# A change to a kernel

A Trainium2 kernel in Tile for eight cores. Each change is traced through the code before it is run; then its result is given, and at the end why.

## The inputs

From the reference program:

~~~python
kernel_name = 'mk_xattn_ffn_d1_seqx_r4_360664'
~~~

The reference program's inputs, by name, type and shape, before any split over the cores:

~~~text
x: bfloat16 [4, 512, 512]
ctx_1024: bfloat16 [4, 512, 256]
L0_xattn_Wq: bfloat16 [512, 512]
L0_xattn_bq: bfloat16 [512]
L0_xattn_Wk: bfloat16 [256, 512]
L0_xattn_bk: bfloat16 [512]
L0_xattn_Wv: bfloat16 [256, 512]
L0_xattn_bv: bfloat16 [512]
L0_xattn_Wkv_dca: bfloat16 [256, 1024]
L0_xattn_bkv_dca: bfloat16 [1024]
L0_xattn_qn_w: bfloat16 [32]
L0_xattn_qn_b: bfloat16 [32]
L0_xattn_kn_w: bfloat16 [32]
L0_xattn_kn_b: bfloat16 [32]
L0_xattn_kn_dca_w: bfloat16 [32]
L0_xattn_kn_dca_b: bfloat16 [32]
L0_xattn_Wo: bfloat16 [512, 512]
L0_xattn_bo: bfloat16 [512]
L0_ffn_Wr: bfloat16 [512, 7]
L0_ffn_br: bfloat16 [7]
L0_ffn_gate_bias: bfloat16 [7]
L0_ffn_Wup: bfloat16 [7, 512, 512]
L0_ffn_bup: bfloat16 [7, 512]
L0_ffn_Wgate: bfloat16 [7, 512, 512]
L0_ffn_bgate: bfloat16 [7, 512]
L0_ffn_Wdown: bfloat16 [7, 512, 512]
L0_ffn_bdown: bfloat16 [7, 512]
L0_ffn_Wsu: bfloat16 [512, 512]
L0_ffn_bsu: bfloat16 [512]
L0_ffn_Wsg: bfloat16 [512, 512]
L0_ffn_bsg: bfloat16 [512]
L0_ffn_Wsd: bfloat16 [512, 512]
L0_ffn_bsd: bfloat16 [512]
~~~

## The kernel

This version passes the check below. Lines that stand in the diff are not repeated here, as marked.

~~~python
import numpy as np
import ml_dtypes
import concourse.bass as bass
from concourse.libnrt import PhysicalAddress, TRN2_NUM_CORES_PER_NODE, get_dma_mask_from_physical, logical_to_physical_core_id
import concourse.tile as tile
from concourse import mybir
BF = mybir.dt.bfloat16
F32 = mybir.dt.float32
AF = mybir.ActivationFunctionType
OP = mybir.AluOpType
AX = mybir.AxisListType
C_ID, C_CEN, C_B, C_EARLY, C_TRI, C_ONE, C_IOTA, C_MASK, C_END = 0, 128, 256, 320, 320, 448, 576, 704, 706
def input_shard_spec():
    return {
        "x": (("core_a", "core_b"), "hbm", None),
        "ctx_1024": (("core_a", "core_b"), None, None),
    }
def _consts():
    p = np.arange(128)
    t = np.zeros((128, C_END), np.float32)
    t[:, C_ID:C_ID + 128] = np.eye(128)
    same = (p[:, None] // 32) == (p[None, :] // 32)
# ... lines 23 to 29 stand in the diff
    t[:, C_MASK] = p < 112
    t[:, C_MASK + 1] = p >= 112
    e = np.zeros((16, 512), np.float32)
    for g in range(4):
        for m in range(128):
            e[4 * g + m // 32, g * 128 + m] = 1.0
    return t.astype(ml_dtypes.bfloat16), e.astype(ml_dtypes.bfloat16)
def kernel(tc, ins, outs):
    nc = tc.nc
    out = outs[0]
    cst_np, exp_np = _consts()
    cst_d = nc.inline_tensor(cst_np, name="cst_tab")
    exp_d = nc.inline_tensor(exp_np, name="exp_tab")
    W = {k: _ap(ins["L0_xattn_" + k]) for k in ("Wq", "bq", "Wk", "bk", "Wv", "bv", "Wkv_dca", "bkv_dca",
                                          "qn_w", "qn_b", "kn_w", "kn_dca_w", "Wo", "bo")}
    F = {k: _ap(ins["L0_ffn_" + k]) for k in ("Wr", "br", "gate_bias", "Wup", "bup", "Wgate", "bgate", "Wdown",
                                         "bdown", "Wsu", "bsu", "Wsg", "bsg", "Wsd", "bsd")}
    with (
        tc.sbuf_pool(name="wts", bufs=1) as wp,
        tc.sbuf_pool(name="acts", bufs=1) as ap,
        tc.sbuf_pool(name="work", bufs=3) as kp,
        tc.psum_pool(name="ps", bufs=1) as pp,
    ):
        pre = tc.sbuf_pool(name="pre", bufs=1)
        pq = pre.__enter__()
        def big(dt=F32):
            return pp.tile([128, 2, 512], dt, name="big", tag="big", bufs=2)
        def one(shape=(128, 512), dt=F32):
            return pp.tile(list(shape), dt, name="one", tag="one", bufs=4)
        nc.scalar.preload_act_table_set("natural_log_exp_and_others")
        wz = pq.tile([128, 512], BF, name="wz")
        nc.vector.memset(wz[:], 0.0)
        wps = one()
# ... lines 63 to 129 stand in the diff
        ones = cst2[:, C_ONE - C_EARLY:C_ONE - C_EARLY + 128]
        iota = cst2[:, C_IOTA - C_EARLY:C_IOTA - C_EARLY + 128]
        cmask = cst2[:, C_MASK - C_EARLY:C_MASK - C_EARLY + 2]
# ... lines 133 to 217 stand in the diff
        lnv = ap.tile([16, 768], F32, name="lnv")
        rstd = ap.tile([16, 768], BF, name="rstd")
        nc.scalar.activation(out=lnv[:, 0:512], in_=stk[0:16, :], func=AF.Ln, bias=eps[0:16, 1:2])
# ... lines 221 to 240 stand in the diff
        for t in range(5):
            ps = one()
            for k in range(2):
                if t < 4:
                    lhs = yt[:, k, t * 128:(t + 1) * 128] if t < 3 else ym3[:, k, :]
                    nc.tensor.matmul(ps[:], lhs, wkv_h[:, k, :, 1, :], start=(k == 0), stop=(k == 1))
# ... lines 247 to 268 stand in the diff
                for kt in range(4):
                    for j in range(2):
                        b = 32 * (2 * pr + j)
# ... lines 272 to 365 stand in the diff
                    nc.tensor.matmul(pu[:, i, :], wu[e][:, k, i * 128:(i + 1) * 128], xg[:, k, n0:n0 + nt],
# ... lines 367 to 392 stand in the diff
            selp = fp.tile([128, 2, 128], BF, name="selp")
            for t in range(2):
                nc.vector.tensor_scalar(out=sel[:, t, :], in0=iota, scalar1=posm[:, t, e - 1:e], scalar2=None,
                                        op0=OP.is_equal)
                nc.vector.tensor_scalar(out=selp[:, t, :], in0=iota, scalar1=posm[:, t, e - 1:e],
                                        scalar2=prob[:, t, e - 1:e], op0=OP.is_equal, op1=OP.mult)
            px = big()
            for k in range(4):
                for t in range(2):
                    nc.tensor.matmul(px[:, 0, k * 128:(k + 1) * 128], xn2[:, t, k * 128:(k + 1) * 128], sel[:, t, :],
                                     start=(t == 0), stop=(t == 1))
            xg = fp.tile([128, 4, 128], BF, name="xg")
            nc.scalar.copy(out=xg[:].rearrange("p k n -> p (k n)"), in_=px[:, 0, :])
            for t in range(2):
                nc.tensor.matmul(px[:, 1, t * 128:(t + 1) * 128], selp[:, t, :], ident, start=True, stop=True)
# ... lines 408 to 414 stand in the diff
            cs = slice(c * 256, (c + 1) * 256)
            acc = one((128, 2, 256))
            for t in range(2):
                nc.tensor.matmul(acc[:, t, :], probT[:, t * 128:(t + 1) * 128], bd[:, cs], start=(t == 0), stop=False,
                                 skip_group_check=True)
                for k in range(4):
                    nc.tensor.matmul(acc[:, t, :], gs[:, k, t * 128:(t + 1) * 128], wdn[0][:, k, cs], start=False,
                                     stop=False, skip_group_check=True)
            for e0 in range(1, 8, 2):
                es = [e for e in (e0, e0 + 1) if e < 8]
                pe = big()
                for i, e in enumerate(es):
                    for k in range(4):
                        nc.tensor.matmul(pe[:, 0, i * 256:(i + 1) * 256], gTs[e][:, k, :], wdn[e][:, k, cs],
                                         start=(k == 0), stop=(k == 3))
                eo = fp.tile([128, 512], BF, name="eo")
                n = 256 * len(es)
                if e0 % 4 == 1:
                    nc.scalar.copy(out=eo[:, 0:n], in_=pe[:, 0, 0:n])
                else:
                    nc.vector.tensor_copy(out=eo[:, 0:n], in_=pe[:, 0, 0:n])
                for i, e in enumerate(es):
                    for t in range(2):
                        nc.tensor.matmul(acc[:, t, :], selTs[e][:, t, :], eo[:, i * 256:(i + 1) * 256], start=False,
                                         stop=(e == 7), skip_group_check=True)
            nc.vector.tensor_tensor(out=mine[c][:], in0=acc[:], in1=x1[:, :, cs], op=OP.add)
        every = [fp.tile([128, 7, 512], BF, name=f"every{c}", bufs=1) for c in range(2)]
        for c in range(2):
            nc.gpsimd.memset(every[c][:], 0.0)
        with tc.collective(replica_groups=[list(range(8))], shared_outs=[e[:] for e in every], sems=2) as cc:
            for arm in tc.SwitchCoreId([mybir.EngineType.Pool]):
                rank, root, masks = routes(arm)
                if not rank:
                    cc.wait_entry_barrier(synchronizes=[])
                for c in range(2):
                    if rank:
                        cc.remote_dma(every[c][:, rank - 1, :], mine[c][:].rearrange("p t d -> p (t d)"),
                                      remote_sem=cc.sems[c], pid=root, routing_id=arm.pa.rid,
                                      dma_engine_mask=masks[rank])
                    else:
                        cc.wait_inc(cc.sems[c], sum(bin(m).count("1") for m in masks[1:]), acquire=[every[c][:]])
        orow = out.rearrange("b (hb t p) d -> p (b hb) t d", hb=2, t=2)
        for c in range(2):
            cs = slice(c * 256, (c + 1) * 256)
            nc.sync.dma_start(out=orow[:, 0, :, cs], in_=mine[c][:])
            nc.sync.dma_start(out=orow[:, 1:8, :, cs], in_=every[c][:].rearrange("p r (t d) -> p r t d", t=2))
        ffn.__exit__(None, None, None)
def routes(arm):
    phys = [logical_to_physical_core_id(lg, arm.node_id_4, trn_type="TRN2") for lg in range(TRN2_NUM_CORES_PER_NODE)]
    first = arm.logical - arm.logical % 8
    masks = [get_dma_mask_from_physical(phys[first + r], phys[first]) for r in range(8)]
    return arm.logical % 8, PhysicalAddress.from_phys(phys[first]).pnc, masks
def dep(tc, later, earlier, sync):
    tc.add_manual_dep(later.ins, earlier.ins.name,
                      mybir.DependencyInfo(mybir.DependencyClass.Sync if sync else mybir.DependencyClass.NoSync,
                                           mybir.DependencyReason.DATA), reason="order")
def x_rows(x):
    return x[0].rearrange("(t p) d -> p t d", p=128)
def _ap(h):
    return h[tuple(slice(None) for _ in h.shape)]
~~~

## The check

Each version is built for the chip and then run in the instruction-level simulator with its race detector on. The run must end, and the outputs must be finite and agree with the reference within bounds. A version can fail by a data race, a semaphore race, a deadlock, NaN or inf, wrong values, a read of memory that it has not written, or a refusal by the build. The simulator fills memory that was never written with NaN and refuses most reads of bytes that still belong to an earlier tile. Tile gives a tile its slot at its first write; tiles of one tag take their slots in the order in which the code first writes them, while other ready work may be reordered; a deadlock over slots is found when the kernel is built.

## Change 1, to the kernel above

~~~diff
--- before.py
+++ after.py
@@ -23,7 +23,7 @@
     t[:, C_CEN:C_CEN + 128] = np.eye(128) - same / 32.0
     t[:, C_TRI:C_TRI + 128] = p[:, None] <= p[None, :]
     t[:, C_ONE:C_ONE + 128] = 1.0
-    t[:, C_IOTA:C_IOTA + 128] = p[None, :]
+    t[:, C_IOTA:C_IOTA + 128] = p[None, :] + 1
     for g in range(4):
         for h in range(16):
             t[:, C_B + g * 16 + h] = ((p // 32 + 4 * g) == h) / 32.0
@@ -63,67 +63,77 @@
         for _ in range(10):
             nc.tensor.matmul(wps[:], wz[:, 0:128], wz[:], start=True, stop=True)
         x_sb = pq.tile([128, 2, 512], BF, name="x_sb")
-        nc.sync.dma_start(out=x_sb[:], in_=x_rows(ins["x"]))
+        y_sb = pq.tile([128, 4, 256], BF, name="y_sb")
         cst = wp.tile([128, C_EARLY], BF, name="cst")
-        nc.scalar.dma_start(out=cst[:], in_=cst_d[:, 0:C_EARLY])
-        y_sb = pq.tile([128, 4, 256], BF, name="y_sb")
-        nc.sync.dma_start(out=y_sb[:], in_=ins["ctx_1024"][0].rearrange("(k p) d -> p k d", p=128))
+        cst2 = wp.tile([128, C_END - C_EARLY], BF, name="cst2")
         wkv = wp.tile([128, 2, 1024], BF, name="wkv")
-        nc.scalar.dma_start(out=wkv[:, :, 0:512], in_=W["Wk"].rearrange("(k p) d -> p k d", p=128))
-        rows = wp.tile([24, 128], BF, name="rows")
-        for i, b in ((4, "bk"), (8, "bv")):
-            v = W[b].rearrange("(g hh two d) -> two g hh d", g=2, hh=4, two=2)
-            for two in range(2):
-                nc.gpsimd.dma_start(
-                    out=rows[i + 2 * two:i + 2 * two + 2, :].rearrange("g (hh d) -> g hh d", hh=4), in_=v[two])
-        nc.sync.dma_start(out=wkv[:, :, 512:1024], in_=W["Wv"].rearrange("(k p) d -> p k d", p=128))
         wd = wp.tile([128, 2, 1024], BF, name="wd")
-        nc.scalar.dma_start(out=wd[:, :, 0:512], in_=W["Wkv_dca"][:, 0:512].rearrange("(k p) d -> p k d", p=128))
         wq = wp.tile([128, 4, 512], BF, name="wq")
-        nc.sync.dma_start(out=wq[:], in_=W["Wq"].rearrange("(k p) d -> p k d", p=128))
-        nc.gpsimd.dma_start(out=rows[12:20, :], in_=W["bkv_dca"].rearrange("(g p) -> g p", p=128))
+        wo = wp.tile([128, 4, 512], BF, name="wo")
+        etab = wp.tile([16, 512], BF, name="etab")
+        vrow = wp.tile([16, 3, 32], BF, name="vrow")
+        rows = wp.tile([12, 128], BF, name="rows")
+        rows2 = wp.tile([9, 128], BF, name="rows2")
+        frows = wp.tile([64, 128], BF, name="frows")
+        bd = wp.tile([8, 512], BF, name="bd")
+        bo_row = wp.tile([1, 512], BF, name="bo_row")
+        wr = wp.tile([128, 4, 16], BF, name="wr")
+        rbr = wp.tile([2, 16], BF, name="rbr")
+        kt = lambda a: a.rearrange("(k p) d -> p k d", p=128)
+        bk_v = W["bk"].rearrange("(g hh two d) -> two g hh d", g=2, hh=4, two=2)
+        bv_v = W["bv"].rearrange("(g hh two d) -> two g hh d", g=2, hh=4, two=2)
+        nc.vector.memset(wr[:], 0.0)
+        nc.vector.memset(rbr[:], 0.0)
+        nc.vector.memset(rbr[0:1, 15:16], -3.0e38)
+        big_loads = []
+        def load(eng, out_ap, in_ap, behind=3):
+            d = eng.dma_start(out=out_ap, in_=in_ap)
+            if len(big_loads) >= behind:
+                dep(tc, d, big_loads[-behind], True)
+            big_loads.append(d)
+        load(nc.sync, y_sb[:], kt(ins["ctx_1024"][0]), 9)
+        load(nc.scalar, cst[:], cst_d[:, 0:C_EARLY], 9)
+        load(nc.sync, x_sb[:], x_rows(ins["x"]), 9)
+        for i in range(2):
+            nc.gpsimd.dma_start(out=rows[4 + 2 * i:6 + 2 * i, :].rearrange("g (hh d) -> g hh d", hh=4),
+                                in_=(bk_v, bv_v)[i][0])
+        nc.gpsimd.dma_start(out=rows[8:12, :], in_=W["bkv_dca"][0:512].rearrange("(g p) -> g p", p=128))
         nc.gpsimd.dma_start(out=rows[0:4, :], in_=W["bq"].rearrange("(g p) -> g p", p=128))
-        for i, b in ((20, "qn_w"), (21, "qn_b"), (22, "kn_w"), (23, "kn_dca_w")):
-            eng = nc.gpsimd if i < 22 else nc.sync
-            eng.dma_start(out=rows[i:i + 1, :].rearrange("a (r d) -> a r d", r=4),
-                          in_=W[b].unsqueeze(0).unsqueeze(0).to_broadcast([1, 4, 32]))
-        etab = wp.tile([16, 512], BF, name="etab")
+        load(nc.scalar, wkv[:, :, 0:512], kt(W["Wk"]), 9)
+        load(nc.sync, wkv[:, :, 512:1024], kt(W["Wv"]), 9)
+        load(nc.scalar, wd[:, :, 0:512], kt(W["Wkv_dca"][:, 0:512]), 9)
+        load(nc.sync, wq[:], kt(W["Wq"]), 4)
         nc.gpsimd.dma_start(out=etab[:], in_=exp_d[:, :])
-        nc.sync.dma_start(out=wd[:, :, 512:1024], in_=W["Wkv_dca"][:, 512:1024].rearrange("(k p) d -> p k d", p=128))
-        wo = wp.tile([128, 4, 512], BF, name="wo")
-        nc.sync.dma_start(out=wo[:], in_=W["Wo"].rearrange("(k p) d -> p k d", p=128))
-        cst2 = wp.tile([128, C_END - C_EARLY], BF, name="cst2")
-        nc.sync.dma_start(out=cst2[:], in_=cst_d[:, C_EARLY:C_END])
-        bo_bc = wp.tile([128, 512], BF, name="bo_bc")
-        nc.gpsimd.dma_start(out=bo_bc[:], in_=W["bo"].unsqueeze(0).to_broadcast([128, 512]))
-        rb = wp.tile([128, 16], BF, name="rb")
-        nc.gpsimd.dma_start(out=rb[:, 0:7], in_=F["br"].unsqueeze(0).to_broadcast([128, 7]))
-        nc.gpsimd.dma_start(out=rb[:, 8:15], in_=F["gate_bias"].unsqueeze(0).to_broadcast([128, 7]))
-        wr = wp.tile([128, 4, 8], BF, name="wr")
+        for i, b in enumerate(("kn_w", "kn_dca_w", "qn_w")):
+            nc.gpsimd.dma_start(out=vrow[:, i, :], in_=W[b].unsqueeze(0).to_broadcast([16, 32]))
+        nc.gpsimd.dma_start(out=rows2[8:9, :].rearrange("a (r d) -> a r d", r=4),
+                            in_=W["qn_b"].unsqueeze(0).unsqueeze(0).to_broadcast([1, 4, 32]))
+        load(nc.sync, wd[:, :, 512:1024], kt(W["Wkv_dca"][:, 512:1024]), 4)
+        load(nc.sync, cst2[:], cst_d[:, C_EARLY:C_END], 4)
+        load(nc.sync, wo[:], kt(W["Wo"]), 4)
+        for i, v in enumerate((bk_v, bv_v)):
+            nc.gpsimd.dma_start(out=rows2[2 * i:2 * i + 2, :].rearrange("g (hh d) -> g hh d", hh=4), in_=v[1])
+        nc.gpsimd.dma_start(out=rows2[4:8, :], in_=W["bkv_dca"][512:1024].rearrange("(g p) -> g p", p=128))
+        nc.gpsimd.dma_start(out=bo_row[:], in_=W["bo"].unsqueeze(0))
         nc.gpsimd.dma_start(out=wr[:, :, 0:7], in_=F["Wr"].rearrange("(k p) e -> p k e", p=128))
-        frows = wp.tile([64, 128], BF, name="frows")
+        for o, b in ((0, "br"), (8, "br")):
+            nc.gpsimd.dma_start(out=rbr[0:1, o:o + 7], in_=F[b].unsqueeze(0))
+        nc.gpsimd.dma_start(out=rbr[1:2, 8:15], in_=F["gate_bias"].unsqueeze(0))
         nc.gpsimd.dma_start(out=frows[0:28, :], in_=F["bup"].rearrange("e (g p) -> (e g) p", p=128))
         nc.gpsimd.dma_start(out=frows[28:32, :], in_=F["bsu"].rearrange("(g p) -> g p", p=128))
         nc.gpsimd.dma_start(out=frows[32:60, :], in_=F["bgate"].rearrange("e (g p) -> (e g) p", p=128))
         nc.gpsimd.dma_start(out=frows[60:64, :], in_=F["bsg"].rearrange("(g p) -> g p", p=128))
-        bd = wp.tile([8, 512], BF, name="bd")
         nc.gpsimd.dma_start(out=bd[0:7, :], in_=F["bdown"][:, :])
         nc.gpsimd.dma_start(out=bd[7:8, :], in_=F["bsd"].unsqueeze(0))
         wu, wg, wdn = [], [], []
         names = [("Wsu", "Wsg", "Wsd", None)] + [("Wup", "Wgate", "Wdown", e) for e in range(7)]
-        loads = []
         for cols in ((0, 1), (2,)):
             for nms in names:
                 e = nms[3]
                 for j in cols:
-                    lst = (wu, wg, wdn)[j]
                     t = wp.tile([128, 4, 512], BF, name=f"{nms[j]}{e}")
-                    src = F[nms[j]] if e is None else F[nms[j]][e]
-                    d = nc.sync.dma_start(out=t[:], in_=src.rearrange("(k p) d -> p k d", p=128))
-                    if len(loads) >= 2:
-                        dep(tc, d, loads[-2], True)
-                    loads.append(d)
-                    lst.append(t)
+                    load(nc.sync, t[:], kt(F[nms[j]] if e is None else F[nms[j]][e]))
+                    (wu, wg, wdn)[j].append(t)
         ident = cst[:, C_ID:C_ID + 128]
         cen = cst[:, C_CEN:C_CEN + 128]
         tri = cst2[:, C_TRI - C_EARLY:C_TRI - C_EARLY + 128]
@@ -133,85 +143,90 @@
         eps = wp.tile([128, 2], F32, name="eps")
         nc.vector.memset(eps[:, 0:1], 1e-5)
         nc.vector.memset(eps[:, 1:2], 1e-6)
+        ym3 = ap.tile([128, 2, 128], BF, name="ym3")
+        yd3 = ap.tile([128, 2, 128], BF, name="yd3")
+        nc.vector.memset(ym3[:], 0.0)
+        nc.vector.memset(yd3[:], 0.0)
+        prob = ap.tile([128, 2, 8], F32, name="prob")
+        pb = ap.tile([128, 2, 8], BF, name="pb")
+        nc.vector.memset(prob[:], 1.0)
+        nc.vector.memset(pb[:], 1.0)
+        v012 = ap.tile([128, 3, 16, 33], BF, name="v012")
+        v3 = ap.tile([128, 16, 66], BF, name="v3")
+        nc.vector.memset(v012[:, :, :, 32:33], 1.0)
         def ln_stats(src, eps_ap, out2):
             st = kp.tile([128, 6], F32, name="st")
             nc.vector.bn_stats(out=st[:], in_=src)
             nc.vector.bn_aggr(out=out2[:, 0:2], in_=st[:])
             nc.scalar.activation(out=out2[:, 2:3], in_=out2[:, 1:2], func=AF.Ln, bias=eps_ap)
             return nc.scalar.activation(out=out2[:, 3:4], in_=out2[:, 2:3], func=AF.Exp, scale=-0.5)
+        yt = ap.tile([128, 2, 512], BF, name="yt")
+        for k in range(2):
+            ps = one((128, 512), BF)
+            for t in range(4):
+                nc.tensor.transpose(ps[:, t * 128:(t + 1) * 128], y_sb[:, t, k * 128:(k + 1) * 128], ident)
+            nc.scalar.copy(out=yt[:, k, :], in_=ps[:])
         xnt = ap.tile([128, 4, 256], BF, name="xnt")
         for t in range(2):
             s4 = kp.tile([128, 4], F32, name="s4")
             ln_stats(x_sb[:, t, :], eps[:, 0:1], s4)
             xn = kp.tile([128, 512], BF, name="xn")
-            nc.vector.tensor_scalar(out=xn[:], in0=x_sb[:, t, :], scalar1=s4[:, 0:1], scalar2=s4[:, 3:4],
-                                    op0=OP.subtract, op1=OP.mult)
+            ap_ins = nc.vector.tensor_scalar(out=xn[:], in0=x_sb[:, t, :], scalar1=s4[:, 0:1], scalar2=s4[:, 3:4],
+                                             op0=OP.subtract, op1=OP.mult)
             ps = one((128, 4, 128), BF)
             for k in range(4):
                 nc.tensor.transpose(ps[:, k, :], xn[:, k * 128:(k + 1) * 128], ident)
-            if t == 0:
-                nc.vector.tensor_copy(out=xnt[:, :, t * 128:(t + 1) * 128], in_=ps[:])
-            else:
-                nc.scalar.copy(out=xnt[:, :, t * 128:(t + 1) * 128], in_=ps[:])
-        yt = ap.tile([128, 2, 512], BF, name="yt")
-        ym3 = ap.tile([128, 2, 128], BF, name="ym3")
-        yd3 = ap.tile([128, 2, 128], BF, name="yd3")
-        nc.gpsimd.memset(ym3[:], 0.0)
-        nc.gpsimd.memset(yd3[:], 0.0)
-        for k in range(2):
-            ps = one((128, 512), BF)
-            for t in range(4):
-                nc.tensor.transpose(ps[:, t * 128:(t + 1) * 128], y_sb[:, t, k * 128:(k + 1) * 128], ident)
-            if k == 0:
-                nc.scalar.copy(out=yt[:, k, :], in_=ps[:])
-            else:
-                nc.vector.tensor_copy(out=yt[:, k, :], in_=ps[:])
-        nc.gpsimd.tensor_copy(out=ym3[:, :, 0:112], in_=yt[:, :, 384:496])
-        nc.gpsimd.tensor_copy(out=yd3[:, :, 112:128], in_=yt[:, :, 496:512])
-        xb = ap.tile([128, 2, 512], F32, name="xb")
-        xb_ins = [nc.gpsimd.tensor_add(out=xb[:, t, :], in0=x_sb[:, t, :], in1=bo_bc[:]) for t in range(2)]
-        rt = wp.tile([128, 24], F32, name="rt")
-        ps = one((128, 24), BF)
-        nc.tensor.transpose(ps[:], rows[:], ident[0:24, 0:24])
+            nc.vector.tensor_copy(out=xnt[:, :, t * 128:(t + 1) * 128], in_=ps[:])
+        rt = wp.tile([128, 12], F32, name="rt")
+        ps = one((128, 12), BF)
+        nc.tensor.transpose(ps[:], rows[:], ident[0:12, 0:12])
         nc.vector.tensor_copy(out=rt[:], in_=ps[:])
-        bk_m = [rt[:, i:i + 1] for i in (4, 5, 8, 9)]
-        bvt = wp.tile([128, 4], F32, name="bvt")
-        nc.gpsimd.tensor_add(out=bvt[:, 0:2], in0=rt[:, 6:8], in1=rt[:, 16:18])
-        nc.gpsimd.tensor_add(out=bvt[:, 2:4], in0=rt[:, 10:12], in1=rt[:, 18:20])
+        bk_m = [rt[:, 4 + g:5 + g] for g in range(4)]
         wkv_h = wkv[:].rearrange("p k (h two d) -> p k h two d", two=2, d=32)
         wk = wp.tile([128, 2, 512], BF, name="wk")
-        for half in range(2):
-            nc.vector.tensor_copy(
-                out=wk[:, :, half * 256:(half + 1) * 256].rearrange("p k (h d) -> p k h d", d=32),
-                in_=wkv_h[:, :, half * 8:(half + 1) * 8, 0, :])
-        raw = [pq.tile([128, 768], BF, name=f"raw{g}") for g in range(4)]
+        with tc.issue_after(ap_ins.ins):
+            for half in range(2):
+                nc.vector.tensor_copy(
+                    out=wk[:, :, half * 256:(half + 1) * 256].rearrange("p k (h d) -> p k h d", d=32),
+                    in_=wkv_h[:, :, half * 8:(half + 1) * 8, 0, :])
+        et3 = wp.tile([16, 3, 512], BF, name="et3")
+        for i in range(3):
+            nc.gpsimd.tensor_mul(out=et3[:, i, :].rearrange("p (h d) -> p h d", d=32),
+                                 in0=etab[:].rearrange("p (h d) -> p h d", d=32),
+                                 in1=vrow[:, i, :].unsqueeze(1).to_broadcast([16, 16, 32]))
+        raw = pq.tile([128, 4, 768], BF, name="raw")
         cw = [pq.tile([128, 768], BF, name=f"cw{g}") for g in range(4)]
         sq = [pq.tile([128, 768], BF, name=f"sq{g}") for g in range(4)]
         qk = [ap.tile([128, 768], BF, name=f"qk{g}") for g in range(4)]
-        stk = one()
-        stq = one((128, 256))
+        psd = one((128, 4, 16))
+        for g in range(4):
+            for k in range(2):
+                nc.tensor.matmul(psd[:, g, :], wd[:, k, g * 128:(g + 1) * 128], yt[:, k, 496:512],
+                                 start=(k == 0), stop=(k == 1))
+        nc.vector.tensor_tensor(out=raw[:, :, 496:512], in0=psd[:],
+                                in1=rt[:, 8:12].unsqueeze(2).to_broadcast([128, 4, 16]), op=OP.add)
         for g in range(4):
             sl = slice(g * 128, (g + 1) * 128)
             ps = one()
             for k in range(2):
                 nc.tensor.matmul(ps[:, 0:496], wk[:, k, sl], yt[:, k, 0:496], start=(k == 0), stop=(k == 1))
-            for k in range(2):
-                nc.tensor.matmul(ps[:, 496:512], wd[:, k, sl], yt[:, k, 496:512], start=(k == 0), stop=(k == 1))
-            nc.scalar.activation(out=raw[g][:, 0:496], in_=ps[:, 0:496], func=AF.Identity, bias=bk_m[g])
-            nc.vector.tensor_scalar(out=raw[g][:, 496:512], in0=ps[:, 496:512], scalar1=rt[:, 12 + g:13 + g],
-                                    scalar2=None, op0=OP.add)
+            nc.scalar.activation(out=raw[:, g, 0:496], in_=ps[:, 0:496], func=AF.Identity, bias=bk_m[g])
             ps = one((128, 256))
             for k in range(4):
                 nc.tensor.matmul(ps[:], wq[:, k, sl], xnt[:, k, :], start=(k == 0), stop=(k == 3))
-            nc.vector.tensor_scalar(out=raw[g][:, 512:768], in0=ps[:], scalar1=rt[:, g:g + 1], scalar2=None,
-                                    op0=OP.add)
+            nc.scalar.activation(out=raw[:, g, 512:768], in_=ps[:], func=AF.Identity, bias=rt[:, g:g + 1])
+        stk = one()
+        stq = one((128, 256))
+        for g in range(4):
             psc = big()
-            nc.tensor.matmul(psc[:, 0, :], cen, raw[g][:, 0:512], start=True, stop=True)
-            nc.tensor.matmul(psc[:, 1, 0:256], cen, raw[g][:, 512:768], start=True, stop=True)
-            nc.scalar.copy(out=cw[g][:, 0:512], in_=psc[:, 0, :])
-            nc.vector.tensor_copy(out=cw[g][:, 512:768], in_=psc[:, 1, 0:256])
-            nc.gpsimd.tensor_mul(out=sq[g][:, 0:512], in0=cw[g][:, 0:512], in1=cw[g][:, 0:512])
-            nc.vector.tensor_mul(out=sq[g][:, 512:768], in0=cw[g][:, 512:768], in1=cw[g][:, 512:768])
+            psf = psc[:].rearrange("p a b -> p (a b)")
+            nc.tensor.matmul(psc[:, 0, :], cen, raw[:, g, 0:512], start=True, stop=True)
+            nc.tensor.matmul(psc[:, 1, 0:256], cen, raw[:, g, 512:768], start=True, stop=True)
+            if g % 2:
+                nc.scalar.copy(out=cw[g][:], in_=psf[:, 0:768])
+            else:
+                nc.vector.tensor_copy(out=cw[g][:], in_=psf[:, 0:768])
+            nc.vector.tensor_mul(out=sq[g][:], in0=cw[g][:], in1=cw[g][:])
             bsel = cst[:, C_B + g * 16:C_B + (g + 1) * 16]
             nc.tensor.matmul(stk[0:16, :], bsel, sq[g][:, 0:512], start=(g == 0), stop=(g == 3))
             nc.tensor.matmul(stq[0:16, :], bsel, sq[g][:, 512:768], start=(g == 0), stop=(g == 3))
@@ -221,20 +236,25 @@
         nc.scalar.activation(out=rstd[:, 0:512], in_=lnv[:, 0:512], func=AF.Exp, scale=-0.5)
         nc.scalar.activation(out=lnv[:, 512:768], in_=stq[0:16, :], func=AF.Ln, bias=eps[0:16, 1:2])
         nc.scalar.activation(out=rstd[:, 512:768], in_=lnv[:, 512:768], func=AF.Exp, scale=-0.5)
+        rt2 = wp.tile([128, 9], F32, name="rt2")
+        ps = one((128, 9), BF)
+        nc.tensor.transpose(ps[:], rows2[:], ident[0:9, 0:9])
+        nc.vector.tensor_copy(out=rt2[:], in_=ps[:])
+        bvt = wp.tile([128, 4], F32, name="bvt")
+        nc.gpsimd.tensor_add(out=bvt[:], in0=rt2[:, 0:4], in1=rt2[:, 4:8])
+        nc.gpsimd.tensor_copy(out=wr[:, :, 8:15], in_=wr[:, :, 0:7])
         def expand(g):
             sl = slice(g * 128, (g + 1) * 128)
             psc = big()
-            nc.tensor.matmul(psc[:, 0, :], etab[:, sl], rstd[:, 0:512], start=True, stop=True)
-            nc.tensor.matmul(psc[:, 1, 0:256], etab[:, sl], rstd[:, 512:768], start=True, stop=True)
             psf = psc[:].rearrange("p a b -> p (a b)")
-            for lo, hi, w in ((0, 496, 22), (496, 512, 23), (512, 768, 20)):
-                nc.vector.scalar_tensor_tensor(out=qk[g][:, lo:hi], in0=psf[:, lo:hi], scalar=rt[:, w:w + 1],
-                                               in1=cw[g][:, lo:hi], op0=OP.mult, op1=OP.mult)
-            nc.vector.tensor_scalar(out=qk[g][:, 512:768], in0=qk[g][:, 512:768], scalar1=rt[:, 21:22], scalar2=None,
+            nc.tensor.matmul(psf[:, 0:496], et3[:, 0, sl], rstd[:, 0:496], start=True, stop=True)
+            nc.tensor.matmul(psf[:, 496:512], et3[:, 1, sl], rstd[:, 496:512], start=True, stop=True)
+            nc.tensor.matmul(psf[:, 512:768], et3[:, 2, sl], rstd[:, 512:768], start=True, stop=True)
+            nc.vector.tensor_mul(out=qk[g][:], in0=psf[:, 0:768], in1=cw[g][:])
+            nc.vector.tensor_scalar(out=qk[g][:, 512:768], in0=qk[g][:, 512:768], scalar1=rt2[:, 8:9], scalar2=None,
                                     op0=OP.add)
-        v012 = ap.tile([128, 3, 16, 33], BF, name="v012")
-        v3 = ap.tile([128, 16, 66], BF, name="v3")
-        nc.gpsimd.memset(v012[:, :, :, 32:33], 1.0)
+        nc.gpsimd.tensor_copy(out=ym3[:, :, 0:112], in_=yt[:, :, 384:496])
+        nc.gpsimd.tensor_copy(out=yd3[:, :, 112:128], in_=yt[:, :, 496:512])
         nc.gpsimd.tensor_copy(out=v3[:, :, 32:33], in_=cmask[:, 0:1].unsqueeze(1).to_broadcast([128, 16, 1]))
         nc.gpsimd.tensor_copy(out=v3[:, :, 65:66], in_=cmask[:, 1:2].unsqueeze(1).to_broadcast([128, 16, 1]))
         expand(0)
@@ -247,22 +267,22 @@
                 else:
                     nc.tensor.matmul(ps[:], yd3[:, k, :], wd[:, k, 512:1024], start=(k == 0), stop=(k == 1))
             dst = v012[:, t, :, 0:32] if t < 3 else (v3[:, :, 0:32] if t == 3 else v3[:, :, 33:65])
-            src = ps[:].rearrange("p (h d) -> p h d", d=32)
-            nc.vector.tensor_copy(out=dst, in_=src)
+            nc.vector.tensor_copy(out=dst, in_=ps[:].rearrange("p (h d) -> p h d", d=32))
         for g in range(1, 4):
             expand(g)
         x1 = ap.tile([128, 2, 512], F32, name="x1")
         xn2 = ap.tile([128, 2, 512], BF, name="xn2")
         xt2 = ap.tile([128, 4, 256], BF, name="xt2")
         mask = ap.tile([128, 2, 8], BF, name="mask")
-        prob = ap.tile([128, 2, 8], F32, name="prob")
         probT = ap.tile([8, 256], BF, name="probT")
         posm = ap.tile([128, 2, 8], F32, name="posm")
         lall = ap.tile([128, 2, 4, 8], F32, name="lall")
-        rl = ap.tile([128, 2, 4, 8], F32, name="rl")
-        tms = {}
+        ctxt = ap.tile([128, 2, 4, 128], BF, name="ctxt")
+        pos, tms, pas = {}, {}, {}
         def attend(t, g):
-            po = one((128, 4, 66))
+            po = one((128, 392))
+            pos[t, g] = po
+            pov = po[:, 0:264].rearrange("p (h m d) -> p h m d", h=4, m=2)
             for pr in range(2):
                 s = big()
                 pt = kp.tile([128, 2, 512], BF, name="pt")
@@ -272,94 +292,75 @@
                         nc.tensor.matmul(s[:, j, kt * 128:(kt + 1) * 128],
                                          qk[g][b:b + 32, kt * 128:(kt + 1) * 128],
                                          qk[g][b:b + 32, 512 + t * 128:512 + (t + 1) * 128], start=True, stop=True)
-                last = nc.scalar.activation(out=pt[:], in_=s[:], func=AF.Exp, scale=float(32 ** -0.5))
+                nc.scalar.activation(out=pt[:], in_=s[:], func=AF.Exp, scale=float(32 ** -0.5))
                 for j in range(2):
                     hh = 2 * pr + j
                     h = 4 * g + hh
-                    nc.tensor.matmul(po[:, hh, :], pt[:, j, 384:512], v3[:, h, :], start=True, stop=False)
+                    nc.tensor.matmul(po[:, 66 * hh:66 * hh + 66], pt[:, j, 384:512], v3[:, h, :], start=True, stop=False)
                     for kt in range(3):
-                        nc.tensor.matmul(po[:, hh, 0:33], pt[:, j, kt * 128:(kt + 1) * 128], v012[:, kt, h, :],
-                                         start=False, stop=(kt == 2))
-            pov = po[:].rearrange("p h (m d) -> p h m d", m=2)
-            la = lall[:, t, g, :].rearrange("p (h m) -> p h m", m=2)
-            ra = rl[:, t, g, :].rearrange("p (h m) -> p h m", m=2)
-            nc.vector.tensor_copy(out=la.unsqueeze(3), in_=pov[:, :, :, 32:33])
-            nc.vector.reciprocal(out=ra, in_=la)
-            tm = kp.tile([128, 2, 4, 32], BF, name="tm", bufs=8)
+                        nc.tensor.matmul(po[:, 66 * hh:66 * hh + 33], pt[:, j, kt * 128:(kt + 1) * 128],
+                                         v012[:, kt, h, :], start=False, stop=(kt == 2))
+            rl = kp.tile([128, 4, 2], F32, name="rl")
+            nc.vector.reciprocal(out=rl[:].unsqueeze(3), in_=pov[:, :, :, 32:33])
+            tm = kp.tile([128, 2, 4, 32], BF, name="tm")
             nc.vector.tensor_tensor(out=tm[:].rearrange("p m h d -> p h m d"), in0=pov[:, :, :, 0:32],
-                                    in1=ra.unsqueeze(3).to_broadcast([128, 4, 2, 32]), op=OP.mult)
+                                    in1=rl[:].unsqueeze(3).to_broadcast([128, 4, 2, 32]), op=OP.mult)
+            nc.vector.tensor_copy(out=lall[:, t, g, :].rearrange("p (h m) -> p h m", m=2).unsqueeze(3),
+                                  in_=pov[:, :, :, 32:33])
             tms[t, g] = tm
-            return last
-        def after(t):
-            ctxt = ap.tile([128, 4, 128], BF, name=f"ctxt{t}")
-            pct = one((128, 4, 128))
-            for g in range(4):
-                for m in range(2):
-                    nc.tensor.matmul(pct[:, g, :], tms[t, g][:, m].rearrange("p h d -> p (h d)"), ident,
-                                     start=(m == 0), stop=(m == 1))
-            nc.vector.tensor_tensor(out=ctxt[:], in0=pct[:], in1=bvt[:].unsqueeze(2).to_broadcast([128, 4, 128]),
-                                    op=OP.add)
-            pa = one()
-            for g in range(4):
-                nc.tensor.matmul(pa[:], ctxt[:, g, :], wo[:, g, :], start=(g == 0), stop=(g == 3))
-            nc.vector.tensor_add(out=x1[:, t, :], in0=pa[:], in1=xb[:, t, :])
+        def residual(t):
+            pas[t] = one()
+            nc.tensor.matmul(pas[t][:], ident, x_sb[:, t, :], start=True, stop=False)
+            nc.tensor.matmul(pas[t][:], ones[0:1, :], bo_row[:], start=False, stop=False)
+        def project(t, g):
+            po = pos[t, g]
+            for m in range(2):
+                nc.tensor.matmul(po[:, 264:392], tms[t, g][:, m].rearrange("p h d -> p (h d)"), ident,
+                                 start=(m == 0), stop=(m == 1))
+            nc.vector.tensor_scalar(out=ctxt[:, t, g, :], in0=po[:, 264:392], scalar1=bvt[:, g:g + 1], scalar2=None,
+                                    op0=OP.add)
+            nc.tensor.matmul(pas[t][:], ctxt[:, t, g, :], wo[:, g, :], start=False, stop=(g == 3))
+        def norm2(t):
+            pa = pas[t]
             s4 = kp.tile([128, 4], F32, name="s4")
-            ln_stats(x1[:, t, :], eps[:, 0:1], s4)
-            nc.vector.tensor_scalar(out=xn2[:, t, :], in0=x1[:, t, :], scalar1=s4[:, 0:1], scalar2=s4[:, 3:4],
-                                    op0=OP.subtract, op1=OP.mult)
+            ln_stats(pa[:], eps[:, 0:1], s4)
+            for half in range(2):
+                hs = slice(half * 256, (half + 1) * 256)
+                nc.vector.tensor_scalar(out=xn2[:, t, hs], in0=pa[:, hs], scalar1=s4[:, 0:1],
+                                        scalar2=s4[:, 3:4], op0=OP.subtract, op1=OP.mult)
+            nc.scalar.copy(out=x1[:, t, :], in_=pa[:])
             ps = one((128, 4, 128), BF)
             for k in range(4):
                 nc.tensor.transpose(ps[:, k, :], xn2[:, t, k * 128:(k + 1) * 128], ident)
             nc.vector.tensor_copy(out=xt2[:, :, t * 128:(t + 1) * 128], in_=ps[:])
-            pg = one((128, 8))
+        def router(t):
+            pg = one((128, 16))
+            nc.tensor.matmul(pg[:], ones[0:2, :], rbr[:], start=True, stop=False)
             for k in range(4):
-                nc.tensor.matmul(pg[:, 0:7], xt2[:, k, t * 128:(t + 1) * 128], wr[:, k, 0:7], start=(k == 0), stop=(k == 3))
-            gt = kp.tile([128, 8], F32, name="gt")
-            bg = kp.tile([128, 8], F32, name="bg")
+                nc.tensor.matmul(pg[:], xt2[:, k, t * 128:(t + 1) * 128], wr[:, k, :], start=False, stop=(k == 3))
+            gt = kp.tile([128, 16], F32, name="gt")
             m8 = kp.tile([128, 8], F32, name="m8")
             mk = kp.tile([128, 8], F32, name="mk")
             zz = kp.tile([128, 8], F32, name="zz")
-            z8 = kp.tile([128, 8], F32, name="z8")
-            sm = kp.tile([128, 2], F32, name="sm")
-            nc.gpsimd.memset(bg[:], -3.0e38)
-            nc.gpsimd.memset(gt[:], 0.0)
-            nc.vector.tensor_add(out=gt[:, 0:7], in0=pg[:, 0:7], in1=rb[:, 0:7])
-            nc.vector.tensor_add(out=bg[:, 0:7], in0=gt[:, 0:7], in1=rb[:, 8:15])
-            nc.vector.max(out=m8[:], in_=bg[:])
-            nc.vector.tensor_scalar(out=mk[:], in0=bg[:], scalar1=m8[:, 1:2], scalar2=None, op0=OP.is_ge)
-            nc.gpsimd.tensor_copy(out=mask[:, t, :], in_=mk[:])
-            nc.vector.tensor_scalar(out=zz[:], in0=mk[:], scalar1=1.0, scalar2=1e30, op0=OP.subtract, op1=OP.mult)
-            nc.vector.tensor_add(out=zz[:], in0=zz[:], in1=gt[:])
-            nc.vector.max(out=z8[:], in_=zz[:])
-            nc.vector.tensor_scalar(out=z8[:, 7:8], in0=z8[:, 0:1], scalar1=-1.0, scalar2=None, op0=OP.mult)
-            ex = nc.scalar.activation(out=zz[:], in_=zz[:], func=AF.Exp, bias=z8[:, 7:8], accum_out=sm[:, 0:1])
+            sm = kp.tile([128, 3], F32, name="sm")
+            nc.vector.tensor_copy(out=gt[:], in_=pg[:])
+            nc.vector.max(out=m8[:], in_=gt[:, 8:16])
+            nc.vector.tensor_scalar(out=mask[:, t, :], in0=gt[:, 8:16], scalar1=m8[:, 1:2], scalar2=None, op0=OP.is_ge)
+            nc.vector.tensor_scalar(out=mk[:], in0=gt[:, 8:16], scalar1=m8[:, 1:2], scalar2=1.0, op0=OP.is_ge,
+                                    op1=OP.subtract)
+            nc.vector.scalar_tensor_tensor(out=zz[:], in0=mk[:], scalar=1e30, in1=gt[:, 0:8], op0=OP.mult, op1=OP.add)
+            nc.vector.reduce_max(out=sm[:, 2:3], in_=zz[:], axis=AX.X, negate=True)
+            ex = nc.scalar.activation(out=zz[:], in_=zz[:], func=AF.Exp, bias=sm[:, 2:3], accum_out=sm[:, 0:1])
             nc.vector.reciprocal(out=sm[:, 1:2], in_=sm[:, 0:1])
-            nc.vector.tensor_scalar(out=prob[:, t, :], in0=zz[:], scalar1=sm[:, 1:2], scalar2=None, op0=OP.mult)
-            nc.gpsimd.memset(prob[:, t, 7:8], 1.0)
-            pb = kp.tile([128, 8], BF, name="pb")
-            nc.vector.tensor_copy(out=pb[:], in_=prob[:, t, :])
+            nc.vector.tensor_scalar(out=prob[:, t, 0:7], in0=zz[:, 0:7], scalar1=sm[:, 1:2], scalar2=None, op0=OP.mult)
+            nc.gpsimd.tensor_copy(out=pb[:, t, 0:7], in_=prob[:, t, 0:7])
             ps = one((8, 128), BF)
-            nc.tensor.transpose(ps[:], pb[:], ident)
+            nc.tensor.transpose(ps[:], pb[:, t, :], ident)
             nc.vector.tensor_copy(out=probT[:, t * 128:(t + 1) * 128], in_=ps[:])
             return ex
-        for g in range(4):
-            attend(0, g)
-        for g in range(4):
-            attend(1, g)
-        after(0)
-        last_exp = after(1)
-        frt = wp.tile([128, 64], F32, name="frt")
-        ps = one((128, 64), BF)
-        nc.tensor.transpose(ps[:], frows[:], ident[0:64, 0:64])
-        nc.vector.tensor_copy(out=frt[:], in_=ps[:])
-        pre.__exit__(None, None, None)
-        ffn = tc.sbuf_pool(name="ffn", bufs=2, reuse_waits="tile")
-        fp = ffn.__enter__()
-        with tc.issue_after(last_exp.ins):
-            nc.scalar.preload_act_table_set("silu_and_others")
-        def glu(e, xg, n0, nt, gT):
+        def up(e, xg, n0, nt):
             col = 28 if e == 0 else 4 * (e - 1)
-            u = fp.tile([128, 4, nt], BF, name=f"u{nt}")
+            u = kp.tile([128, 4, nt], BF, name="u")
             pu = one((128, 4, nt))
             for i in range(4):
                 for k in range(4):
@@ -367,26 +368,60 @@
                                      start=(k == 0), stop=(k == 3))
             nc.vector.tensor_tensor(out=u[:], in0=pu[:],
                                     in1=frt[:, col:col + 4].unsqueeze(2).to_broadcast([128, 4, nt]), op=OP.add)
-            sl = fp.tile([128, 4, nt], BF, name=f"sl{nt}")
+            return u
+        def gate(e, u, gT):
+            col = 32 + (28 if e == 0 else 4 * (e - 1))
+            nt = u.shape[2]
+            sl = kp.tile([128, 4, nt], BF, name="sl")
             ph = one((128, 4, nt))
             for i in range(4):
                 for k in range(4):
                     nc.tensor.matmul(ph[:, i, :], wg[e][:, k, i * 128:(i + 1) * 128], u[:, k, :],
                                      start=(k == 0), stop=(k == 3))
-            for i in range(4):
-                c = 32 + col + i
-                with tc.issue_after(last_exp.ins):
-                    nc.scalar.activation(out=sl[:, i, :], in_=ph[:, i, :], func=AF.Silu, bias=frt[:, c:c + 1])
+            with tc.issue_after(last_exp.ins):
+                for i in range(4):
+                    nc.scalar.activation(out=sl[:, i, :], in_=ph[:, i, :], func=AF.Silu, bias=frt[:, col + i:col + i + 1])
             nc.vector.tensor_mul(out=gT, in0=sl[:], in1=u[:])
+        attend(0, 0)
+        attend(0, 1)
+        residual(0)
+        project(0, 0)
+        attend(0, 2)
+        project(0, 1)
+        attend(0, 3)
+        project(0, 2)
+        frt = wp.tile([128, 64], F32, name="frt")
+        ps = one((128, 64), BF)
+        nc.tensor.transpose(ps[:], frows[:], ident[0:64, 0:64])
+        nc.vector.tensor_copy(out=frt[:], in_=ps[:])
+        attend(1, 0)
+        project(0, 3)
+        norm2(0)
+        attend(1, 1)
+        residual(1)
+        project(1, 0)
+        router(0)
+        attend(1, 2)
+        project(1, 1)
+        u0 = up(0, xt2, 0, 128)
+        attend(1, 3)
+        project(1, 2)
+        project(1, 3)
+        norm2(1)
+        last_exp = router(1)
+        with tc.issue_after(last_exp.ins):
+            nc.scalar.preload_act_table_set("silu_and_others")
         gs = ap.tile([128, 4, 256], BF, name="gs")
-        for t in range(2):
-            glu(0, xt2[:], t * 128, 128, gs[:, :, t * 128:(t + 1) * 128])
+        gate(0, u0, gs[:, :, 0:128])
+        gate(0, up(0, xt2, 128, 128), gs[:, :, 128:256])
+        pre.__exit__(None, None, None)
+        ffn = tc.sbuf_pool(name="ffn", bufs=2, reuse_waits="tile")
+        fp = ffn.__enter__()
         pcs = one((128, 2, 8))
         nc.tensor.matmul(pcs[:, 0, :], tri, mask[:, 0, :], start=True, stop=True)
         nc.tensor.matmul(pcs[:, 1, :], ones, mask[:, 0, :], start=True, stop=False)
         nc.tensor.matmul(pcs[:, 1, :], tri, mask[:, 1, :], start=False, stop=True)
         nc.vector.tensor_tensor(out=posm[:], in0=pcs[:], in1=mask[:], op=OP.mult)
-        nc.vector.tensor_scalar(out=posm[:], in0=posm[:], scalar1=-1.0, scalar2=None, op0=OP.add)
         selTs, gTs = {}, {}
         for e in range(1, 8):
             sel = fp.tile([128, 2, 128], BF, name="sel")
@@ -408,7 +443,7 @@
             selT = fp.tile([128, 2, 128], BF, name=f"selT{e}", bufs=1)
             nc.vector.tensor_copy(out=selT[:].rearrange("p t n -> p (t n)"), in_=px[:, 1, 0:256])
             gT = fp.tile([128, 4, 128], BF, name=f"gT{e}", bufs=1)
-            glu(e, xg[:], 0, 128, gT[:])
+            gate(e, up(e, xg, 0, 128), gT[:])
             selTs[e], gTs[e] = selT, gT
         mine = [ap.tile([128, 2, 256], BF, name=f"mine{c}") for c in range(2)]
         for c in range(2):
~~~

### Trace

1. The diff, in order.
   - `C_IOTA` becomes `p + 1`.
   - Loads are rewritten. `rows` shrinks to 12 rows, with new tiles `rows2`, `vrow`, `rbr`, `bo_row`. `wr` has 16 columns. `load` adds dependencies through `big_loads`.
   - Several memsets move to the vector engine.
   - `rt`, `wk`, new `et3`, one `raw` tile, `psd`, and a split g loop.
   - `rt2`, `bvt`; `expand` uses `et3`.
   - `po` is `[128, 392]`; `tm` drops to 3 buffers. `residual`, `project`, `norm2`, `router` replace `after`.
   - `up`/`gate` replace `glu`, with tiles in `kp`; `pre` closes later.
   - The `-1` on `posm` is dropped.

2. Iota and `posm`. Does dropping `-1` shift positions? `pcs * mask` gives 1, 2, ... for chosen tokens and 0 otherwise. The table now holds 1..128, exact in bf16. Zero matches no column and position 129 is dropped, as -1 and 128 were before. The selection is identical.

3. Bias rows. `rows[4+2*i:6+2*i]` takes `(bk_v, bv_v)[i][0]`, so rows 4-5 and 6-7 are the key halves, and `bk_m = rt[:, 4+g:5+g]` reads them. Rows 8-11 hold `bkv_dca[0:512]`, read as `rt[:, 8:12]`; rows 0-3 hold `bq`. All 12 are written. `rows2` gets 0-1, 2-3 (`v[1]`), 4-7 (`bkv_dca[512:1024]`) and 8 (`qn_b`): all 9. `bvt = rt2[:, 0:4] + rt2[:, 4:8]` equals the old two halves.

4. The transpose of `rows2` writes nine bf16 elements per partition, an odd count. Does that corrupt anything? The Trainium skill's PSUM page says 1- and 2-byte transposes write in pairs and an odd count zeroes the half-word after the last. There is one run from the start of a bank-padded tile, so elements 0-8 land in place and only slot 9 is zeroed. Nothing reads it, since `tensor_copy(out=rt2[:], in_=ps[:])` covers nine columns. A builder rule against odd counts is not shown.

5. Load dependencies. The order is y, cst, x, Wk, Wv, wd0 with `behind` 9, so no edge. `wq` is seventh with `behind` 4 and waits on `big_loads[-4]`, x. wd1 waits on Wk, cst2 on Wv, wo on wd0; each weight then waits on the third before it. Every edge points to an earlier DMA whose input needs no compute, so no cycle. `wr` and `rbr` are memset before their DMAs in code, giving tracked overlaps. `kt` as a lambda is used only for loads; `for kt` in `attend` is local.

6. Statistics and `raw`. `psd[:, g, :]` runs start then stop for g = 0..3 in one bank. A later start clears bits of finished groups, not data. The vector add fills `raw[:, :, 496:512]` for all g; activations fill 0:496 and 512:768. The 768 columns are complete before `cen` is applied. `stk` and `stq` hold two of four `one` slots through a loop that otherwise uses `big`, so no slot cycle.

7. `expand`. `et3` index 0 is `kn_w`, 1 `kn_dca_w`, 2 `qn_w`. Ranges 0:496, 496:512, 512:768 use 0, 1, 2, matching the old scalars 22, 23, 20. `etab` is one-hot per 32 columns and multiplies `w[d]`, so products are exact. Columns 496:512 start a second group in bank 0 after the first is complete; columns 512:768 lie in bank 1. The multiply has one PSUM input, `psf`, and one SBUF input, `cw[g]`: legal.

8. `po` banks. 392 * 4 = 1568 bytes fits one bank. For hh = 0, `po[:, 0:66]` starts, three adds go to 0:33; then hh = 1 starts at 66, and hh = 3 ends at 264. `project` later starts on 264:392 and m = 1 adds. Does that start destroy the attention sums? By the PSUM page it clears bits, not data, and nothing accumulates in 0:264 afterward. `tm`'s read precedes the project matmul through `tms`, and the `lall` read touches the same bank of the same tile, which Tile serializes. No collision.

9. `pas[t]` stays open across `project(t, 0..3)`. It has its own bank, so starts in `po` banks do not clear its bits. `residual` starts with `ident` times `x_sb`, adds `ones[0:1, :]` times `bo_row`, and four `wo` products follow, stop at g = 3. That is x + bo + attention. `x_sb` lives in `pre`, whose exit comes after `residual(1)`.

10. Slots of `one`, four, in first-write order: po00, po01, pas0, po02, po03, frt's ps, po10, norm2's ps, po11, pas1, pg0, its ps, po12, pu, po13. At po02, po00 was read by `project(0, 0)`, leaving po01 and pas0. At po10, po03 and pas0 live. At pas1, po10 and po11. At router(0)'s ps at most po11, pas1, pg. At pu, po12 and pas1; at po13, the same plus a releasable pu. Never more than three others are held, and each release but those of pas0 and pas1 depends only on earlier allocations. `tm` with three buffers has at most two live: tm00, tm01, then project(0,0), and so on.

11. Router. `rbr` row 0 is br, 0, br, -3e38; row 1 adds `gate_bias` in 8:15. `wr[:, :, 8:15]` is a GpSimd copy of 0:7 between SBUF bytes; columns 7 and 15 remain zero. So `gt[:, 0:7]` are logits, `gt[:, 8:15]` biased ones, column 15 is -3e38, finite in bf16 and fp32. `mk` is 0 or -1; `zz = mk * 1e30 + gt`; column 7 becomes -1e30 and its exponential 0. The negated maximum is the bias. No infinity arises. `prob` and `pb` column 7 keep the memset 1.0, and `pb`'s feeds `bsd`.

12. `norm2` reads `pa` on both engines; the accesses are on one tile, so Tile orders them. Each vector instruction has one PSUM tensor input. `x1` is then the full residual for the last add.

13. `up`/`gate`. `last_exp` is bound by `router(1)` before the first `gate`; `frt` before the first `up`. `xt2` as a tile is indexed like `xg`. `u0` survives to `gate(0, u0, ...)` with three buffers. Columns `32 + 28` and `32 + 4*(e-1)` match the old `32 + col`.

14. Space. `kp` gains 6144 for `u` and `sl` and loses 2560 from `tm`; `wp` gains about 3.5 KiB, mainly `et3`; `ap` loses 4096 for `xb`; the `ffn` pool loses 4096. The net is slightly negative, and `pre` (about 23.5 KiB) remains smaller than `ffn` (about 30.5 KiB in the printed lines).

15. No printed line gives a fault. The riskiest new access is the long-open `pas[t]` accumulation between starts in other tiles, closed by its own bank from `pas[t] = one()`. The residual doubt is a builder objection to the nine-column transpose or a keyword such as `negate=True`. The forecast is a pass.

Verdict before the run: it passes the check (chance of passing: 83 in 100).

### Result

The version passed the check.

## Why change 1 passed

A near version produced NaN or inf:

~~~text
concourse.bass_interp.WorkerFailure: Worker process crashed during simulation: 1 (exit code 1), 2 (exit code 1), 3 (exit code 1), 4 (exit code 1), 5 (exit code 1), 6 (exit code 1), 7 (exit code 1), 8 (exit code 1)
Worker 1 raised bass_rust.NonfiniteError: one_281 has 512 nan elements, 25%
(The other workers' errors are in this exception's `raised`, and on stderr.)
~~~

From that version to this one:

~~~diff
--- before.py
+++ after.py
@@ -73,5 +73,5 @@
         etab = wp.tile([16, 512], BF, name="etab")
         vrow = wp.tile([16, 3, 32], BF, name="vrow")
-        rows = wp.tile([16, 128], BF, name="rows")
+        rows = wp.tile([12, 128], BF, name="rows")
         rows2 = wp.tile([9, 128], BF, name="rows2")
         frows = wp.tile([64, 128], BF, name="frows")
@@ -97,5 +97,5 @@
         for i in range(2):
             nc.gpsimd.dma_start(out=rows[4 + 2 * i:6 + 2 * i, :].rearrange("g (hh d) -> g hh d", hh=4),
-                                in_=(bk_v, bv_v)[0][i] if i == 0 else bv_v[0])
+                                in_=(bk_v, bv_v)[i][0])
         nc.gpsimd.dma_start(out=rows[8:12, :], in_=W["bkv_dca"][0:512].rearrange("(g p) -> g p", p=128))
         nc.gpsimd.dma_start(out=rows[0:4, :], in_=W["bq"].rearrange("(g p) -> g p", p=128))
@@ -178,7 +178,7 @@
                 nc.tensor.transpose(ps[:, k, :], xn[:, k * 128:(k + 1) * 128], ident)
             nc.vector.tensor_copy(out=xnt[:, :, t * 128:(t + 1) * 128], in_=ps[:])
-        rt = wp.tile([128, 16], F32, name="rt")
-        ps = one((128, 16), BF)
-        nc.tensor.transpose(ps[:], rows[:], ident[0:16, 0:16])
+        rt = wp.tile([128, 12], F32, name="rt")
+        ps = one((128, 12), BF)
+        nc.tensor.transpose(ps[:], rows[:], ident[0:12, 0:12])
         nc.vector.tensor_copy(out=rt[:], in_=ps[:])
         bk_m = [rt[:, 4 + g:5 + g] for g in range(4)]
~~~

The easiest place to break is the bias tile that goes through the tensor engine. `nc.tensor.transpose(ps[:], rows[:], ident[0:12, 0:12])` turns each partition of `rows` into one column of `ps`. A partition left as NaN comes out as a NaN column.

Here `rows` has 12 partitions and four DMAs fill them all: 0-3 from `bq`, 4-5 and 6-7 from `(bk_v, bv_v)[i][0]`, and 8-11 from `bkv_dca[0:512]`.

The near version declared `rows` with 16 partitions. Its DMAs filled the same twelve, because its source expression also gives `bk_v[0]` and then `bv_v[0]`. Partitions 12-15 had no writer, and `ident[0:16, 0:16]` took them in. The message, `one_281 has 512 nan elements, 25%`, fits: 4 of 16 rows times 128 is 512, a quarter of 2048. The name is a `one` tile, so the count is of `ps`, which was `[128, 16]` there: four of its columns are NaN and the other twelve are not. In the simulator's transpose a NaN row stays in its own column.

The rule, that unwritten memory is NaN, comes from the check's description; the shapes come from the code. `rows2` (9 of 9) and `frows` (64 of 64) are also full.

On a chip. No chip run of this version is shown, and a pass in the simulator leaves that open.

The trace in hindsight. The forecast was right. Step 3 decided it: it counted all 12 rows of `rows` and all 9 of `rows2` before their transposes.

Step 14 has one wrong figure, "`pre` (about 23.5 KiB)": `wz`, `x_sb`, `y_sb`, `raw`, `cw` and `sq` come to 23552 bytes per partition, which is 23 KiB. The comparison with `ffn` (31232 bytes, 30.5 KiB) is unaffected. Its other figures stand, though it leaves out that `ap` also loses 256 bytes for the old `rl` and gains 32 for `pb`.

The run settles step 15's doubts: the nine-column transpose and `negate=True` both build. Step 4 had left the first of these open, since no builder rule on odd counts was shown.

To carry over. When a staging tile that is transposed on the tensor engine is resized or repacked, add up the partitions its DMAs write and compare the sum with the tile's height and the identity's slice.
